# A change to a kernel

A Trainium2 kernel in Tile. Each change is traced through the code before it is run; then its result is given, and at the end why.

## The inputs

From the reference program:

~~~python
kernel_name = 'mk_macaron_d2_jaxref_r8_f4e529'
~~~

The reference program's inputs, by name, type and shape:

~~~text
L0_attn_x: float32 [8, 256, 128]
L0_attn_W_dq: float32 [128, 32]
L0_attn_W_uq: float32 [32, 128]
L0_attn_W_dkv: float32 [128, 32]
L0_attn_W_uk: float32 [32, 128]
L0_attn_W_uv: float32 [32, 128]
L0_attn_W_o: float32 [128, 128]
L0_ffn_norm_weight: float32 [128]
L0_ffn_router_weight: float32 [8, 128]
L0_ffn_gate_up_weight: float32 [8, 704, 128]
L0_ffn_down_weight: float32 [8, 128, 352]
L0_ffn_residual_alpha: float32 []
L1_attn_gate_W: float32 [1152, 128]
L1_attn_value_W: float32 [128, 128]
L1_attn_gamma: float32 [128]
L1_attn_beta: float32 [128]
L1_ffn_W_r: float32 [128, 128]
L1_ffn_W_k: float32 [128, 128]
L1_ffn_W_v: float32 [128, 128]
L1_ffn_mu_r: float32 [128]
L1_ffn_mu_k: float32 [128]
~~~

## The kernel

This version passes the check below. Parts that the changes do not touch are left out, as marked.

~~~python
from contextlib import ExitStack
import concourse.bass as bass
import concourse.tile as tile
from concourse import mybir
from concourse.masks import make_identity
from concourse._compat import with_exitstack
F32 = mybir.dt.float32
BF16 = mybir.dt.bfloat16
F16 = mybir.dt.float16
I32 = mybir.dt.int32
U32 = mybir.dt.uint32
AF = mybir.ActivationFunctionType
ALU = mybir.AluOpType
AX = mybir.AxisListType
PSUM = bass.MemoryType.PSUM
DRAM = bass.MemoryType.DRAM
P = 128
NG = 4
GT = 4
S = 256
E = 8
HID = 352
NT = NG * GT
NH2 = 2
HT = NT // NH2
NS = 23
HC = (0, 128, 224)
ROUND = float(3 * 2**22)
NH = 16
DK = 8
DC = 32
SHIFTS = (0, -32, -16, -4, -1, 1, 4, 16, 32)
PAD = 32
# ... lines 34 to 42 stand in the diff
    ps = ctx.enter_context(tc.tile_pool(name="ps", bufs=8, space=PSUM))
    def ctile(name, shape, dtype=F32):
        return const.tile(shape, dtype, tag=name, name=name)
# ... lines 46 to 100 stand in the diff
    nc.gpsimd.memset(before, 1.0)
    nc.gpsimd.affine_select(
        out=before, in_=before, compare_op=ALU.is_gt, fill=0.0, base=0,
        pattern=[[1, P]], channel_multiplier=-1,
# ... lines 105 to 107 left out
    same_e = ctile("same_e", [P, E], BF16)
# ... lines 109 to 116 left out
        pattern=[[E, HT], [0, E]], channel_multiplier=-1,
    )
    iota_r = ctile("iota_r", [P, P], F16)
    nc.gpsimd.iota(
        iota_r, pattern=[[1, P]], base=0, channel_multiplier=0, allow_small_or_imprecise_dtypes=True
    )
    iota_t = ctile("iota_t", [P, NS])
    nc.gpsimd.iota(
        iota_t, pattern=[[1, NS]], base=0, channel_multiplier=0, allow_small_or_imprecise_dtypes=True
    )
    iota_e = ctile("iota_e", [P, E])
    nc.gpsimd.iota(
        iota_e, pattern=[[1, E]], base=0, channel_multiplier=0, allow_small_or_imprecise_dtypes=True
    )
    tok1 = ctile("tok1", [P, HT])
    nc.gpsimd.iota(
        tok1, pattern=[[P, HT]], base=1, channel_multiplier=1, allow_small_or_imprecise_dtypes=True
    )
    minus_half = ctile("minus_half", [P, 2 * HT])
    nc.gpsimd.memset(minus_half, -0.5)
    euler = ctile("euler", [P, HT])
# ... lines 138 to 158 stand in the diff
        st = wk.tile([P, GT, 6], F32, tag="st", name="st", bufs=3)
        mv = wk.tile([P, GT, 2], F32, tag="mv", name="mv", bufs=3)
        for t in range(GT):
            nc.vector.bn_stats(st[:, t, :], src[:, t, :])
        for t in range(GT):
            nc.vector.bn_aggr(mv[:, t, :], st[:, t, :])
        n = 2 if moe else 1
        vv = wk.tile([P, n, GT], F32, tag=f"vv{n}", name="vv", bufs=3)
# ... lines 167 to 171 left out
        rs = wk.tile([P, n, GT], F32, tag=f"rs{n}", name="rs", bufs=3)
# ... lines 173 to 176 left out
    def normalise(dst, src, mv, rs, k=0):
# ... lines 178 to 182 left out
    def transposed(src, n=GT):
        pt = bank([P, GT, P], "pt")
        for t in range(n):
            nc.tensor.transpose(pt[:, t, :], src[:, t, :], ident)
        return pt
    def layer_norm_T(g):
        mv, rs = stats(x[g])
        y = wk.tile([P, GT, P], F32, tag="y", name="y")
        normalise(y, x[g], mv, rs)
        return transposed(y)
    def moe_layer(n):
        r = {
            "rows": [
                dram.tile([HT * P, P], F32, name=f"rows{n}{h}", tag=f"rows{n}{h}")
                for h in range(NH2)
            ],
# ... lines 199 to 271 stand in the diff
        hs = slice(HT * h, HT * h + HT)
        top, which = r["top"][:, hs, :], r["which"][:, hs, :]
        wf = wk.tile([P, 2, HT, 1], F32, tag="wf", name="wf")
        nc.vector.tensor_copy(wf, which[:, :, 0:2].rearrange("p t c -> p c t").unsqueeze(3))
        shape = [P, 2, HT, E]
        oh = wk.tile(shape, F32, tag="oh", name="oh")
        nc.vector.tensor_tensor(
            oh, wf.to_broadcast(shape), iota_e.unsqueeze(1).unsqueeze(1).to_broadcast(shape),
            ALU.is_equal,
        )
        m = wk.tile([P, HT * E], BF16, tag="m", name="m")
# ... lines 283 to 292 stand in the diff
        nc.tensor.matmul(flat, lhsT=before, rhs=m, start=True, stop=False)
# ... lines 294 to 309 stand in the diff
        nc.vector.tensor_scalar(nt, nt, ROUND, ROUND, ALU.add, ALU.subtract)
        end = wk.tile([P, E], F32, tag="end", name="end")
        nc.vector.tensor_tensor_scan(end, one8, nt, 0.0, ALU.mult, ALU.add)
        base = wk.tile([P, E], F32, tag="base", name="base")
        nc.vector.tensor_tensor(base, end, nt, ALU.subtract)
        nc.vector.tensor_scalar(base, base, float(P), None, ALU.mult)
        slot = wk.tile([P, HT, E], F32, tag="slot", name="slot")
# ... lines 317 to 329 left out
        row = wk.tile([P, 2 * HT], F32, tag="row", name="row")
# ... lines 331 to 334 left out
        nc.vector.tensor_tensor(
            hit, iota_t.unsqueeze(1).to_broadcast(wide), tl.unsqueeze(2).to_broadcast(wide),
            ALU.is_equal,
        )
        val = wk.tile(wide, F16, tag="val", name="val", bufs=1)
        for c in range(2):
            cs = slice(HT * c, HT * c + HT)
            nc.vector.tensor_tensor(
# ... lines 343 to 358 stand in the diff
            end[0:1, 0 : E - 1].unsqueeze(1).to_broadcast([1, NS, E - 1]), ALU.is_ge,
        )
# ... lines 361 to 383 stand in the diff
                i = i0 + j
                nc.gpsimd.indirect_dma_start(
# ... lines 386 to 483 stand in the diff
            if gc < 4:
# ... lines 485 to 499 stand in the diff
    BLOCKS = ((0, 0), (1, 0), (1, 1))
# ... lines 501 to 514 stand in the diff
            kT = now["wk"].tile([P, 4, GT * P], F32, tag="kT", name="kT")
            for b in range(2):
                seq[2 * g + b].update(cT=cT, qT=qT, kT=kT, va=va[g % 2], t=2 * b)
        def heads_in(g, h2):
            cT, qT, kT = (seq[2 * g][n] for n in ("cT", "qT", "kT"))
# ... lines 520 to 543 left out
        def batch(units):
            work = []
            for kind, n in units:
                i, k = divmod(n, 6)
                for j in (2 * (k % 2), 2 * (k % 2) + 1):
                    work.append((kind, i, k // 2, j, bank([P, 4, P], "sc")))
            for kind, i, block, j, sc in work:
                q, k = BLOCKS[block]
                if q == k:
                    mask = mask_q if kind == "max" else mask_k
                    nc.tensor.matmul(sc, lhsT=ident_b, rhs=mask, start=True, stop=False)
            for hg in range(4):
                for kind, i, block, j, sc in work:
                    q, k = BLOCKS[block]
                    r = slice(32 * j, 32 * j + 32)
                    qs = seq[i]["qT"][r, hg, bass.ts(seq[i]["t"] + q, P)]
                    ks = seq[i]["kT"][r, hg, bass.ts(seq[i]["t"] + k, P)]
                    lhsT, rhs = (qs, ks) if kind == "max" else (ks, qs)
                    nc.tensor.matmul(
                        sc[:, hg, :], lhsT=lhsT, rhs=rhs, start=(q != k),
                        stop=(q != k or hg == 3),
                    )
            for kind, i, block, j, sc in work:
                if kind == "max":
                    if block == 0:
                        dst = mpad[i % 2][0][:, :, j, DK]
                    else:
                        if "tmp" not in seq[i]:
                            seq[i]["tmp"] = wk.tile([P, 2, 4, 4], F32, tag="mtmp", name="mtmp")
                        dst = seq[i]["tmp"][:, block - 1, j, :]
                    nc.vector.tensor_reduce(out=dst, in_=sc, axis=AX.X, op=ALU.max, negate=True)
                else:
                    if block not in seq[i]:
# ... lines 577 to 588 stand in the diff
            dst = seq[i]["qT"][:, :, bass.ts(seq[i]["t"] + q, P)]
            nc.vector.tensor_tensor(dst, dst, pm, ALU.add)
        def values(i, q):
            po = bank([P, 4, P], "po")
            for hg in range(4):
                for k in range(q + 1):
                    for j in range(4):
                        nc.tensor.matmul(
                            po[32 * j : 32 * j + 32, hg, :],
                            lhsT=seq[i]["va"][:, seq[i]["t"] + k, 4 * hg + j, :],
                            rhs=seq[i][q + k][:, j, hg, :], start=(k == 0), stop=(k == q),
                        )
# ... lines 601 to 610 stand in the diff
                seq[i]["o"][:, q, :].rearrange("p (h j d) -> p h j d", h=4, d=DK),
                pa[:, :, :, 0:DK], ri.to_broadcast([P, 4, 4, DK]), ALU.mult,
            )
        def turn_out(i):
            pt = transposed(seq[i]["o"], 2)
            oT = wk.tile([P, 2, P], F32, tag="oT", name="oT")
            nc.scalar.copy(oT, pt[:, 0:2, :])
            seq[i]["oT"] = oT
        def add_out(i):
            pr = bank([P, 2, P], "pr")
            for q in range(2):
                nc.tensor.matmul(
                    pr[:, q, :], lhsT=seq[i]["oT"][:, q, :], rhs=wo, start=True, stop=True
                )
            dst = x[i // 2][:, seq[i]["t"] : seq[i]["t"] + 2, :]
            nc.vector.tensor_tensor(dst, dst, pr, ALU.add)
        follow = {}
# ... lines 628 to 683 stand in the diff
        nc.gpsimd.memset(yT[:, :, 0:1], 0.0)
        nc.scalar.copy(yT[:, :, 1 : S + 1], pt.rearrange("p (b t) d -> p b (t d)", b=2))
        cur, prev = yT[:, :, 1 : S + 1], yT[:, :, 0:S]
        df = now["wk"].tile([P, 2, S], F32, tag="w5", name="df")
        nc.gpsimd.tensor_tensor(df, cur, prev, ALU.subtract)
        xk = wk.tile([P, 2, S], F32, tag="xk", name="xk")
        nc.vector.scalar_tensor_tensor(xk, df, mu_k, prev, ALU.mult, ALU.add)
        xr = now["wk"].tile([P, 2, S], F32, tag="xr", name="xr")
# ... lines 692 to 700 left out
        rk = now["wk"].tile([P, GT * P], F32, tag="w1", name="rk", bufs=3)
        nc.scalar.activation(rk, pk, AF.Relu)
        ka = now["wk"].tile([P, GT * P], F32, tag="w2", name="ka")
        nc.gpsimd.tensor_tensor(ka, rk, rk, ALU.mult)
        r = now["wk"].tile([P, GT, P], F32, tag="w4", name="r")
# ... lines 706 to 709 left out
        rv = now["wk"].tile([P, GT, P], F32, tag="w3", name="rv")
# ... lines 711 to 716 left out
        pt = layer_norm_T(g)
        yT = wk.tile([P, GT * P], F32, tag="nT", name="yT", bufs=3)
        nc.scalar.copy(yT, pt.rearrange("p t d -> p (t d)"))
        return yT
    def shift_body(g, yT):
# ... lines 722 to 725 left out
        vT = now["wk"].tile([P, 2, S + 2 * PAD], F32, tag="w6", name="vT")
# ... lines 727 to 730 left out
        for n, s in enumerate(SHIFTS):
# ... lines 732 to 736 left out
            gs = now["wk"].tile([P, 2, S], F32, tag="w1", name="gs", bufs=3)
# ... lines 738 to 741 left out
            if on not in acc:
                acc[on] = now["wk"].tile([P, 2, S], F32, tag="w4" if on == "vector" else "w5", name=f"acc_{on}")
                eng.tensor_tensor(acc[on], gs, shifted, ALU.mult)
            else:
                pd = now["wk"].tile([P, 2, S], F32, tag="w2" if on == "vector" else "w3", name=f"pd_{on}")
# ... lines 747 to 749 left out
        po = bank([P, GT, P], "po")
        flat = acc["vector"].rearrange("p b s -> p (b s)")
        for t in range(GT):
            nc.tensor.transpose(po[:, t, :], flat[:, bass.ts(t, P)], ident)
        mv, rs = stats(po)
        z = wk.tile([P, GT, P], F32, tag="y", name="z")
        normalise(z, po, mv, rs)
        shape = [P, GT, P]
# ... lines 758 to 800 stand in the diff
            if 2 < i + 1 < len(todo):
                if i + 1 == NG - 1:
# ... lines 803 to 811 stand in the diff
    import numpy as np
    import concourse.bacc as bacc
# ... lines 814 to 841 stand in the diff
    for name, v in host.items():
        v = np.ascontiguousarray(v)
        arrays[f"in_{name}"] = v
        args[name] = nc.dram_tensor(
            f"in_{name}", v.shape, mybir.dt.from_np(v.dtype), kind="ExternalInput"
        ).ap()
    out = nc.dram_tensor("out_0", (NG * GT * P, P), F32, kind="ExternalOutput").ap()
# ... lines 849 to 852 left out
~~~

## The check

Each version is built for the chip and then run in the instruction-level simulator with its race detector on. The run must end, and the outputs must be finite and agree with the reference within bounds. A version can fail by a data race, a semaphore race, a deadlock, NaN or inf, wrong values, a read of memory that it has not written, or a refusal by the build. The simulator fills memory that was never written with NaN and refuses most reads of bytes that still belong to an earlier tile. Tile gives a tile its slot at its first write; tiles of one tag take their slots in the order in which the code first writes them, while other ready work may be reordered; a deadlock over slots is found when the kernel is built.

## Change 1, to the kernel above

~~~diff
--- before.py
+++ after.py
@@ -34,9 +34,33 @@
 NEG = -1e30
 LN_EPS = 1e-5
 RMS_EPS = 1e-6
+class InOrder:
+    def __init__(self, tc, engine):
+        self.tc, self.engine, self.last, self.on = tc, engine, None, True
+    def __getattr__(self, name):
+        do = getattr(self.engine, name)
+        def issue(*args, **kw):
+            ins = do(*args, **kw)
+            if self.on:
+                self.tc.keep_in_program_order(ins)
+            self.last = ins
+            return ins
+        return issue
+    def value_load(self, *args, **kw):
+        with self.tc.issue_after(self.last.ins):
+            return self.engine.value_load(*args, **kw)
+class Engines:
+    def __init__(self, tc):
+        self.nc = tc.nc
+        self.all = []
+        for name in ("tensor", "vector", "scalar", "gpsimd", "sync"):
+            setattr(self, name, InOrder(tc, getattr(tc.nc, name)))
+            self.all.append(getattr(self, name))
+    def __getattr__(self, name):
+        return getattr(self.nc, name)
 @with_exitstack
 def tile_macaron(ctx: ExitStack, tc: tile.TileContext, a: dict, out: bass.AP):
-    nc = tc.nc
+    nc = Engines(tc)
     const = ctx.enter_context(tc.tile_pool(name="const", bufs=1))
     wk = ctx.enter_context(tc.tile_pool(name="wk", bufs=2))
     dram = ctx.enter_context(tc.tile_pool(name="dram", bufs=1, space=DRAM))
@@ -46,55 +70,40 @@
     x = [ctile(f"x{g}", [P, GT, P]) for g in range(NG)]
     xv = a["x"].rearrange("(g t p) d -> g p t d", p=P, t=GT)
     nc.sync.dma_start(out=x[0], in_=xv[0])
-    norm_w = ctile("norm_w", [P, 1])
-    nc.scalar.dma_start(out=norm_w, in_=a["norm_w"])
-    router = ctile("router", [P, E])
-    nc.scalar.dma_start(out=router, in_=a["routerT"])
-    ha = ctile("ha", [P, 1])
-    nc.scalar.dma_start(out=ha, in_=a["alpha"].partition_broadcast(P))
+    few = ctile("few", [P, E + 4])
+    nc.scalar.dma_start(out=few, in_=a["few"])
+    router, norm_w, ha = few[:, 0:E], few[:, E : E + 1], few[:, E + 1 : E + 2]
+    mu_r, mu_k = few[:, E + 2 : E + 3], few[:, E + 3 : E + 4]
+    nc.sync.dma_start(out=x[1], in_=xv[1])
     gu = ctile("gu", [P, E, 2 * HID])
     dw = ctile("dw", [P, E, len(HC), P])
     nc.vector.memset(dw[0:32, :, 2, :], 0.0)
-    for g in range(1, NG):
+    half = E // 2
+    nc.sync.dma_start(out=gu[:, 0:half, :], in_=a["guT"][:, 0:half, :])
+    nc.sync.dma_start(out=dw[:, :, 0:2, :], in_=a["dwT"][:, :, 0:2, :])
+    nc.sync.dma_start(out=dw[32:P, :, 2, :], in_=a["dwT"][32:P, :, 2, :])
+    nc.sync.dma_start(out=gu[:, half:E, :], in_=a["guT"][:, half:E, :])
+    for g in range(2, NG):
         nc.sync.dma_start(out=x[g], in_=xv[g])
-    for e in range(E):
-        nc.sync.dma_start(out=gu[:, e, :], in_=a["guT"][e])
-        nc.scalar.dma_start(
-            out=dw[:, e, 0:2, :], in_=a["dwT"][e, 0:256, :].rearrange("(c p) d -> p c d", p=P)
-        )
-        nc.scalar.dma_start(out=dw[32:P, e, 2, :], in_=a["dwT"][e, 256:352, :])
-    wd = ctile("wd", [P, 2, 2 * DC])
-    for k in range(2):
-        nc.sync.dma_start(out=wd[:, k, 0:DC], in_=a["W_dq"])
-        nc.sync.dma_start(out=wd[:, k, DC : 2 * DC], in_=a["W_dkv"])
-    wu = ctile("wu", [P, P])
-    for k in range(2):
-        nc.sync.dma_start(out=wu[2 * DC * k : 2 * DC * k + DC, :], in_=a["W_uq"])
-        nc.sync.dma_start(out=wu[2 * DC * k + DC : 2 * DC * (k + 1), :], in_=a["W_uk"])
-    wuv = ctile("wuv", [2 * DC, P])
-    nc.sync.dma_start(out=wuv[DC : 2 * DC, :], in_=a["W_uv"])
-    wo = ctile("wo", [P, P])
-    nc.sync.dma_start(out=wo, in_=a["W_o"])
-    wr = ctile("wr", [P, P])
-    nc.sync.dma_start(out=wr, in_=a["WrT"])
-    wkk = ctile("wkk", [P, P])
-    nc.sync.dma_start(out=wkk, in_=a["WkT"])
-    wv = ctile("wv", [P, P])
-    nc.sync.dma_start(out=wv, in_=a["WvT"])
-    mu_r = ctile("mu_r", [P, 1])
-    nc.sync.dma_start(out=mu_r, in_=a["mu_r"])
-    mu_k = ctile("mu_k", [P, 1])
-    nc.sync.dma_start(out=mu_k, in_=a["mu_k"])
-    vw = ctile("vw", [P, P])
-    nc.sync.dma_start(out=vw, in_=a["valueT"])
-    gw = ctile("gw", [P, len(SHIFTS) * P])
-    nc.sync.dma_start(out=gw, in_=a["gateT"])
+    parts = {}
+    width = 0
+    for name, n in (
+        ("wd", 4 * DC), ("wup", 4 * P), ("wuv", P), ("wo", P), ("wr", P), ("wkk", P), ("wv", P),
+        ("vw", P), ("gw", len(SHIFTS) * P),
+    ):
+        parts[name] = slice(width, width + n)
+        width += n
+    rest = ctile("rest", [P, width])
+    wd, wup, wuv, wo, wr, wkk, wv, vw, gw = (rest[:, c] for c in parts.values())
+    wup = wup.rearrange("p (h r) -> p h r", r=32)
     gamma = ctile("gamma", [P, P])
-    nc.sync.dma_start(out=gamma, in_=a["gamma"].partition_broadcast(P))
     beta = ctile("beta", [P, P])
-    nc.sync.dma_start(out=beta, in_=a["beta"].partition_broadcast(P))
+    def load_rest():
+        nc.sync.dma_start(out=rest, in_=a["rest"])
+        nc.sync.dma_start(out=gamma, in_=a["gamma"].partition_broadcast(P))
+        nc.sync.dma_start(out=beta, in_=a["beta"].partition_broadcast(P))
     ident = ctile("ident", [P, P])
-    make_identity(nc, ident)
+    make_identity(tc.nc, ident)
     ident_b = ctile("ident_b", [P, P], BF16)
     nc.vector.tensor_copy(ident_b, ident)
     before = ctile("before", [P, P], BF16)
@@ -138,21 +147,36 @@
     nc.gpsimd.memset(euler, 2.718281828459045)
     one8 = ctile("one8", [P, E])
     nc.vector.memset(one8, 1.0)
-    onerow = ctile("onerow", [P, 1])
-    nc.vector.tensor_reduce(
-        out=onerow, in_=ident.rearrange("p (j r) -> p j r", r=32)[:, :, DK], axis=AX.X, op=ALU.add
-    )
     nc.vector.tensor_scalar(ha, ha, -0.5, 2.0, ALU.max, ALU.min)
     nc.vector.tensor_scalar(ha, ha, 0.5, None, ALU.mult)
+    spare = ctile("spare", [P, 1])
+    nc.scalar.activation(spare, one8[:, 0:1], AF.Silu)
+    onerow = ctile("onerow", [P, 1])
     mask_q = ctile("mask_q", [P, 4, P], BF16)
     mask_k = ctile("mask_k", [P, 4, P], BF16)
-    wup = ctile("wup", [P, NH, 32])
     va = [ctile(f"va{k}", [P, GT, NH, 32]) for k in range(2)]
     mpad = [[ctile(f"mpad{b}{q}", [P, 4, 4, 32]) for q in range(2)] for b in range(2)]
+    def later_constants():
+        nc.vector.tensor_reduce(
+            out=onerow, in_=ident.rearrange("p (j r) -> p j r", r=32)[:, :, DK], axis=AX.X,
+            op=ALU.add,
+        )
+        for mask, step in ((mask_q, -1), (mask_k, 1)):
+            nc.gpsimd.memset(mask, 0.0)
+            yield
+            nc.gpsimd.affine_select(
+                out=mask, in_=mask, compare_op=ALU.is_ge, fill=NEG, base=0,
+                pattern=[[0, 4], [step, P]], channel_multiplier=-step,
+            )
+            yield
+        for v in va:
+            nc.gpsimd.memset(v[:, :, :, DK:32], 1.0)
+            yield
+        for row in mpad:
+            for m in row:
+                nc.gpsimd.memset(m, 0.0)
+                yield
     now = {}
-    def later(what, *args, **kw):
-        pin(what(*args, **kw))
-    pin = tc.keep_in_program_order
     def bank(shape, name):
         return ps.tile(shape, F32, tag="b", name=name)
     def stats(src, moe=False):
@@ -199,73 +223,68 @@
             "ys": [
                 dram.tile([NS * P, P], F32, name=f"ys{n}{h}", tag=f"ys{n}{h}") for h in range(NH2)
             ],
-            "take": [], "expert": [],
+            "take": [], "expert": [], "ready": set(),
         }
         for name, shape, dtype in (
             ("top", [P, NT, 8], F32), ("which", [P, NT, 8], U32), ("w", [P, NT, 2], F32),
             ("slot", [P, NH2, 2 * HT], U32), ("ab", [P, 2, NT], F32), ("mv", [P, NT, 2], F32),
-            ("rs", [P, NH2, 2, HT], F32), ("nb", [P, NT], F32),
+            ("rs", [P, 2, NT], F32),
         ):
             r[name] = ctile(f"{name}{n}", shape, dtype)
         for h in range(NH2):
             r["take"].append(ctile(f"take{n}{h}", [P, NS], U32))
             r["expert"].append(ctile(f"expert{n}{h}", [1, NS], I32))
         return r
-    def moe_norms(h, r):
-        hs = slice(HT * h, HT * h + HT)
-        mv, rs = r["mv"][:, hs, :], r["rs"][:, h]
-        st = wk.tile([P, HT, 6], F32, tag="st8", name="st", bufs=1)
-        for i in range(HT):
-            nc.vector.bn_stats(st[:, i, :], x[2 * h + i // GT][:, i % GT, :])
-        for i in range(HT):
-            nc.vector.bn_aggr(mv[:, i, :], st[:, i, :])
-        vv = wk.tile([P, 2, HT], F32, tag="vv2", name="vv")
-        nc.vector.tensor_scalar(vv[:, 0, :], mv[:, :, 1], LN_EPS, None, ALU.add)
+    def moe_route(g, r):
+        gs = slice(GT * g, GT * g + GT)
+        mv, rs = r["mv"][:, gs, :], r["rs"][:, 1, gs]
+        st = wk.tile([P, GT, 6], F32, tag="st", name="st", bufs=3)
+        for t in range(GT):
+            nc.vector.bn_stats(st[:, t, :], x[g][:, t, :])
+        yield
+        for t in range(GT):
+            nc.vector.bn_aggr(mv[:, t, :], st[:, t, :])
+        vv = wk.tile([P, GT], F32, tag="vvr", name="vv")
         nc.vector.tensor_scalar(
-            vv[:, 1, :], mv[:, :, 1], 1.0 + RMS_EPS, LN_EPS * RMS_EPS, ALU.mult, ALU.add
-        )
-        nc.gpsimd.tensor_tensor(
-            rs, vv, minus_half.rearrange("p (n t) -> p n t", n=2), ALU.pow
-        )
-        nc.vector.scalar_tensor_tensor(
-            r["nb"][:, hs], mv[:, :, 0], -1.0, rs[:, 1, :], ALU.mult, ALU.mult
-        )
-        nc.vector.tensor_scalar(r["ab"][:, 0, hs], rs[:, 0, :], 0.5, 1.0, ALU.mult, ALU.add)
-        nc.vector.scalar_tensor_tensor(
-            r["ab"][:, 1, hs], mv[:, :, 0], -0.5, rs[:, 0, :], ALU.mult, ALU.mult
-        )
-        yield
-    def moe_route(g, r):
+            vv, mv[:, :, 1], 1.0 + RMS_EPS, LN_EPS * RMS_EPS, ALU.mult, ALU.add
+        )
+        nc.gpsimd.tensor_tensor(rs, vv, minus_half[:, 0:GT], ALU.pow)
+        yield
+        nb = wk.tile([P, GT], F32, tag="nb", name="nb")
+        nc.vector.scalar_tensor_tensor(nb, mv[:, :, 0], -1.0, rs, ALU.mult, ALU.mult)
         n = wk.tile([P, GT, P], F32, tag="y", name="n")
-        for t in range(GT):
-            i = GT * g + t
-            sc = r["rs"][:, g // 2, 1, i % HT : i % HT + 1]
+        for t in (1, 0, 3, 2):
             if t % 2 == 0:
                 nc.vector.tensor_scalar(
-                    n[:, t, :], x[g][:, t, :], r["mv"][:, i, 0:1], sc, ALU.subtract, ALU.mult
+                    n[:, t, :], x[g][:, t, :], mv[:, t, 0:1], rs[:, t : t + 1],
+                    ALU.subtract, ALU.mult,
                 )
             else:
                 nc.scalar.activation(
-                    n[:, t, :], x[g][:, t, :], AF.Identity, bias=r["nb"][:, i : i + 1], scale=sc
+                    n[:, t, :], x[g][:, t, :], AF.Identity, bias=nb[:, t : t + 1],
+                    scale=rs[:, t : t + 1],
                 )
         nc.sync.dma_start(
             out=r["rows"][g // 2].rearrange("(g t p) d -> g p t d", p=P, t=GT)[g % 2], in_=n
         )
         yield
         pt = transposed(n)
-        nT = wk.tile([P, GT * P], F32, tag="nTr", name="nT", bufs=1)
+        nT = wk.tile([P, GT * P], F32, tag="nTr", name="nT", bufs=2)
         nc.scalar.activation(nT, pt.rearrange("p t d -> p (t d)"), AF.Copy, scale=norm_w)
+        yield
         pl = bank([P, GT, E], "pl")
         for t in range(GT):
             nc.tensor.matmul(
                 pl[:, t, :], lhsT=nT[:, bass.ts(t, P)], rhs=router, start=True, stop=True
             )
+        yield
         lg = wk.tile([P, GT, E], F32, tag="lg", name="lg")
         nc.vector.tensor_copy(lg, pl)
-        yield
         for t in range(GT):
             i = GT * g + t
             nc.vector.max(r["top"][:, i, :], lg[:, t, :])
+        for t in range(GT):
+            i = GT * g + t
             nc.vector.max_index(r["which"][:, i, :], r["top"][:, i, :], lg[:, t, :])
         yield
     def moe_plan(h, r):
@@ -283,10 +302,16 @@
         nc.vector.tensor_tensor(
             m.rearrange("p (t e) -> p t e", e=E), oh[:, 0], oh[:, 1], ALU.add
         )
+        dl = wk.tile([P, HT], F32, tag="dl", name="dl")
+        nc.vector.tensor_tensor(dl, top[:, :, 1], top[:, :, 0], ALU.subtract)
+        yield
         pc = bank([HT * E, P], "pc")
         nc.tensor.matmul(pc, lhsT=m, rhs=ones_b, start=True, stop=True)
         sums = wk.tile([HT * E, P], BF16, tag="sums", name="sums")
         nc.scalar.copy(sums, pc)
+        ex = wk.tile([P, HT], F32, tag="ex", name="ex")
+        nc.gpsimd.tensor_tensor(ex, euler, dl, ALU.pow)
+        yield
         pp = bank([P, HT + 1, E], "pp")
         nc.tensor.matmul(pp[:, HT, :], lhsT=sums, rhs=same_e[0 : HT * E], start=True, stop=True)
         flat = pp.rearrange("p t e -> p (t e)")[:, 0 : HT * E]
@@ -294,16 +319,6 @@
         nc.tensor.matmul(
             flat, lhsT=sums, rhs=earlier.rearrange("p t e -> p (t e)"), start=False, stop=True
         )
-        dl = wk.tile([P, HT], F32, tag="dl", name="dl")
-        nc.vector.tensor_tensor(dl, top[:, :, 1], top[:, :, 0], ALU.subtract)
-        ex = wk.tile([P, HT], F32, tag="ex", name="ex")
-        nc.gpsimd.tensor_tensor(ex, euler, dl, ALU.pow)
-        den = wk.tile([P, HT], F32, tag="den", name="den")
-        nc.vector.tensor_scalar(den, ex, 1.0, None, ALU.add)
-        nc.vector.reciprocal(den, den)
-        w = r["w"][:, hs, :]
-        nc.vector.tensor_scalar(w[:, :, 0], den, ha, None, ALU.mult)
-        nc.vector.tensor_tensor(w[:, :, 1], ex, w[:, :, 0], ALU.mult)
         yield
         nt = wk.tile([P, E], F32, tag="nt", name="nt")
         nc.vector.tensor_scalar(nt, pp[:, HT, :], 63.5, 1.0 / P, ALU.add, ALU.mult)
@@ -343,16 +358,21 @@
                 val[:, cs, :], hit[:, cs, :],
                 tok1.unsqueeze(2).to_broadcast([P, HT, NS]), ALU.mult,
             )
+        yield
         pi = bank([P, NS], "pi")
-        for i in range(2 * HT):
-            at = wk.tile([P, P], F16, tag="at", name="at", bufs=4)
-            nc.vector.tensor_scalar(at, iota_r, row[:, i : i + 1], None, ALU.is_equal)
-            nc.tensor.matmul(
-                pi, lhsT=at, rhs=val[:, i, :], start=(i == 0), stop=(i == 2 * HT - 1)
-            )
-            if i % 4 == 3:
+        ats = []
+        for i in range(2 * HT + GT):
+            if i >= GT:
+                nc.tensor.matmul(
+                    pi, lhsT=ats[i - GT], rhs=val[:, i - GT, :], start=(i == GT),
+                    stop=(i == 2 * HT + GT - 1),
+                )
+            if i < 2 * HT:
+                at = wk.tile([P, P], F16, tag="at", name="at", bufs=2 * GT)
+                nc.vector.tensor_scalar(at, iota_r, row[:, i : i + 1], None, ALU.is_equal)
+                ats.append(at)
+            if i % GT == GT - 1:
                 yield
-        nc.vector.tensor_scalar(r["take"][h], pi, -1.0, 0.0, ALU.add, ALU.max)
         le = wk.tile([1, NS, E - 1], F32, tag="le", name="le")
         nc.vector.tensor_tensor(
             le, iota_t[0:1, :].unsqueeze(2).to_broadcast([1, NS, E - 1]),
@@ -361,23 +381,39 @@
         ef = wk.tile([1, NS], F32, tag="ef", name="ef")
         nc.vector.tensor_reduce(out=ef, in_=le, axis=AX.X, op=ALU.add)
         nc.vector.tensor_copy(r["expert"][h], ef)
+        nc.vector.tensor_scalar(r["take"][h], pi, -1.0, 0.0, ALU.add, ALU.max)
+        r["ready"].add(h)
+        yield
         nc.vector.tensor_copy(r["slot"][:, h, :], s)
+        den = wk.tile([P, HT], F32, tag="den", name="den")
+        nc.vector.tensor_scalar(den, ex, 1.0, None, ALU.add)
+        nc.vector.reciprocal(den, den)
+        w = r["w"][:, hs, :]
+        nc.vector.tensor_scalar(w[:, :, 0], den, ha, None, ALU.mult)
+        nc.vector.tensor_tensor(w[:, :, 1], ex, w[:, :, 0], ALU.mult)
+        vl = wk.tile([P, HT], F32, tag="vl", name="vl")
+        nc.vector.tensor_scalar(vl, r["mv"][:, hs, 1], LN_EPS, None, ALU.add)
+        rs = r["rs"][:, 0, hs]
+        nc.gpsimd.tensor_tensor(rs, vl, minus_half[:, 0:HT], ALU.pow)
+        yield
+        nc.vector.tensor_scalar(r["ab"][:, 0, hs], rs, 0.5, 1.0, ALU.mult, ALU.add)
+        nc.vector.scalar_tensor_tensor(
+            r["ab"][:, 1, hs], r["mv"][:, hs, 0], -0.5, rs, ALU.mult, ALU.mult
+        )
         yield
     def moe_half(h, r):
-        yield from moe_norms(h, r)
-        for g in (2 * h, 2 * h + 1):
-            yield from moe_route(g, r)
+        yield from together(moe_route(2 * h, r), moe_route(2 * h + 1, r))
         yield from moe_plan(h, r)
-    def moe_experts(r):
+    def moe_experts(r, sizes, plain):
         held = {}
         tiles = [(h, i) for h in range(NH2) for i in range(NS)]
-        sizes = [[1, 1, 2, 4, 4, 4, 4, 3], [4, 4, 4, 4, 4, 3]]
         batches = [
             (h, sum(sizes[h][:b]), k) for h in range(NH2) for b, k in enumerate(sizes[h])
         ]
-        first = {(h, i): n for n, (h, i, k) in enumerate(batches)}
         last = {(h, i + k - 1): n for n, (h, i, k) in enumerate(batches)}
-        def fetch(n):
+        fetched = []
+        def fetch():
+            n = len(fetched)
             h, i0, k = batches[n]
             xs = wk.tile([P, GT, P], F32, tag="xs", name="xs", bufs=4)
             for j in range(k):
@@ -386,98 +422,107 @@
                     out=xs[:, j, :], out_offset=None, in_=r["rows"][h],
                     in_offset=bass.IndirectOffsetOnAxis(ap=r["take"][h][:, i : i + 1], axis=0),
                 )
-            held[n] = xs
+            fetched.append(xs)
         def ready(n):
             h, i0, k = batches[n]
-            pt = transposed(held[n], k)
+            pt = transposed(fetched[n], k)
             nT = wk.tile([P, GT * P], F32, tag="nT", name="nT", bufs=3)
             nc.scalar.activation(
                 nT[:, : k * P], pt.rearrange("p t d -> p (t d)")[:, : k * P], AF.Copy, scale=norm_w
             )
             for j in range(k):
                 held[h, i0 + j] = nT[:, bass.ts(j, P)]
-        ups = []
-        def up(h, i):
-            nT = held[h, i]
-            with ExitStack() as stack:
-                if len(ups) > 1:
-                    stack.enter_context(tc.issue_after(ups[-2].ins))
-                e = nc.tensor.value_load(r["expert"][h][0:1, i : i + 1], min_val=0, max_val=E - 1)
+        def number(k):
+            h, i = tiles[k]
+            return nc.tensor.value_load(
+                r["expert"][h][0:1, i : i + 1], min_val=0, max_val=E - 1
+            )
+        def up(k, e):
+            nT = held.pop(tiles[k])
             w = gu[:, bass.ds(e, 1), :].rearrange("p o h -> p (o h)")
             pg = bank([P, HID], "pg")
             nc.tensor.matmul(pg, lhsT=nT, rhs=w[:, 0:HID], start=True, stop=True)
             pu = bank([P, HID], "pu")
-            ups.append(
-                nc.tensor.matmul(pu, lhsT=nT, rhs=w[:, HID : 2 * HID], start=True, stop=True)
-            )
+            nc.tensor.matmul(pu, lhsT=nT, rhs=w[:, HID : 2 * HID], start=True, stop=True)
             sg = wk.tile([P, HID], F32, tag="sg", name="sg")
-            nc.scalar.activation(sg, pg, AF.Silu)
             hid = wk.tile([P, HID], F32, tag="hid", name="hid")
-            nc.vector.tensor_tensor(hid, sg, pu, ALU.mult)
-            return e, hid
-        def turn(e, hid):
+            if k < plain:
+                nc.scalar.activation(sg, pg, AF.Tanh, scale=0.5)
+                nc.vector.scalar_tensor_tensor(sg, sg, 1.0, pg, ALU.add, ALU.mult)
+                nc.vector.scalar_tensor_tensor(hid, sg, 0.5, pu, ALU.mult, ALU.mult)
+            else:
+                nc.scalar.activation(sg, pg, AF.Silu)
+                nc.vector.tensor_tensor(hid, sg, pu, ALU.mult)
+            return hid
+        def turn(hid):
             ph = bank([P, len(HC), P], "ph")
             for c, c0 in enumerate(HC):
                 nc.tensor.transpose(ph[:, c, :], hid[:, c0 : c0 + P], ident)
             hT = wk.tile([P, len(HC), P], F32, tag="hT", name="hT")
             nc.scalar.copy(hT, ph)
-            return e, hT
-        def down(h, i, e, hT):
+            return hT
+        def down(e, hT):
             po = bank([P, P], "po")
             w = dw[:, bass.ds(e, 1), :, :].rearrange("p o c d -> p (o c) d")
             for c in range(len(HC)):
                 nc.tensor.matmul(
                     po, lhsT=hT[:, c, :], rhs=w[:, c, :], start=(c == 0), stop=(c == len(HC) - 1)
                 )
+            return po
+        def store(k, po):
+            h, i = tiles[k]
             ys = wk.tile([P, P], F32, tag="ys", name="ys", bufs=4)
             nc.vector.tensor_copy(ys, po)
             nc.sync.dma_start(out=r["ys"][h][i * P : (i + 1) * P, :], in_=ys)
         def begin():
-            fetch(0)
-            fetch(1)
-            fetch(2)
-            yield
+            for _ in range(4):
+                fetch()
             ready(0)
             yield
-        def work(beside):
-            upped, turned = {}, {}
-            for k in range(len(tiles) + 2):
-                if k < len(tiles):
-                    h, i = tiles[k]
-                    n = first.get((h, i))
-                    if n is not None and n + 3 < len(batches):
-                        if batches[n + 3][:2] == (1, 0):
-                            run(beside[0])
-                        fetch(n + 3)
-                    n = last.get((h, i))
-                    if n is not None and n + 1 < len(batches):
-                        ready(n + 1)
-                    upped[k] = up(h, i)
-                if 0 <= k - 1 < len(tiles):
-                    turned[k - 1] = turn(*upped.pop(k - 1))
-                if k - 2 >= 0:
-                    down(*tiles[k - 2], *turned.pop(k - 2))
-                if k < len(tiles) and (h == 0 or (i >= 2 and i % 4 != 3)):
-                    next(beside[h], None)
-                yield
-            for b in beside:
-                run(b)
-        return begin(), work
-    def moe_back(h, r, lag):
+        numbers, upped, turned = {}, {}, {}
+        def step(k, beside=()):
+            if k < len(tiles):
+                if k not in numbers:
+                    numbers[k] = number(k)
+                n = last.get(tiles[k])
+                if n is not None and n + 1 < len(batches):
+                    while len(fetched) < n + 2:
+                        fetch()
+                    ready(n + 1)
+                upped[k] = up(k, numbers[k])
+                if k + 1 < len(tiles) and tiles[k + 1][0] in r["ready"]:
+                    numbers[k + 1] = number(k + 1)
+                if n is not None:
+                    while len(fetched) < min(n + 5, len(batches)) and (
+                        batches[len(fetched)][0] in r["ready"]
+                    ):
+                        fetch()
+            if 0 <= k - 1 < len(tiles):
+                turned[k - 1] = turn(upped.pop(k - 1))
+            po = None
+            if k - 2 >= 0:
+                po = down(numbers.pop(k - 2), turned.pop(k - 2))
+            for work, n in beside:
+                for _ in range(n):
+                    next(work, None)
+            if po is not None:
+                store(k - 2, po)
+        return begin(), step
+    def moe_back(h, r, lag=4):
         due = []
         def weighted(g, c, back):
             for t in range(GT):
                 if c == 0:
                     i = GT * g + t
-                    pin(nc.scalar.activation(
+                    nc.scalar.activation(
                         x[g][:, t, :], x[g][:, t, :], AF.Identity,
                         bias=r["ab"][:, 1, i : i + 1], scale=r["ab"][:, 0, i : i + 1],
-                    ))
+                    )
             for t in range(GT):
-                pin(nc.vector.scalar_tensor_tensor(
+                nc.vector.scalar_tensor_tensor(
                     x[g][:, t, :], back[:, t, :], r["w"][:, GT * g + t, c : c + 1], x[g][:, t, :],
                     ALU.mult, ALU.add,
-                ))
+                )
         for k in range(2 * 2 * GT + lag):
             gc, t = divmod(k, GT)
             g, c = 2 * h + gc // 2, gc % 2
@@ -485,15 +530,23 @@
                 if t == 0:
                     back = wk.tile([P, GT, P], F32, tag="back", name="back", bufs=2)
                 at = HT * c + GT * (g % 2) + t
-                pin(nc.gpsimd.indirect_dma_start(
+                nc.gpsimd.indirect_dma_start(
                     out=back[:, t, :], out_offset=None, in_=r["ys"][h],
                     in_offset=bass.IndirectOffsetOnAxis(ap=r["slot"][:, h, at : at + 1], axis=0),
-                ))
+                )
                 if t == GT - 1:
                     due.append((k + lag, g, c, back))
-            if due and due[0][0] == k:
+            if due and due[0][0] <= k:
                 weighted(*due.pop(0)[1:])
             yield
+    def together(*works):
+        works = list(works)
+        while works:
+            for work in list(works):
+                if next(work, run) is run:
+                    works.remove(work)
+                else:
+                    yield
     def run(work):
         for _ in work:
             pass
@@ -501,14 +554,38 @@
     def attention():
         LAG = 7
         seq = [{} for _ in range(2 * NG)]
-        def norm_in(g):
-            pt = layer_norm_T(g)
+        into = [{} for _ in range(NG)]
+        def in_stats(g):
+            st = wk.tile([P, GT, 6], F32, tag="st", name="st", bufs=3)
+            for t in range(GT):
+                nc.vector.bn_stats(st[:, t, :], x[g][:, t, :])
+            into[g]["st"] = st
+        def in_power(g):
+            mv = wk.tile([P, GT, 2], F32, tag="mv", name="mv", bufs=3)
+            for t in range(GT):
+                nc.vector.bn_aggr(mv[:, t, :], into[g]["st"][:, t, :])
+            vv = wk.tile([P, GT], F32, tag="vva", name="vv")
+            nc.vector.tensor_scalar(vv, mv[:, :, 1], LN_EPS, None, ALU.add)
+            rs = wk.tile([P, GT], F32, tag="rsa", name="rs")
+            nc.gpsimd.tensor_tensor(rs, vv, minus_half[:, 0:GT], ALU.pow)
+            into[g].update(mv=mv, rs=rs)
+        def in_norm(g):
+            mv, rs = into[g]["mv"], into[g]["rs"]
+            y = wk.tile([P, GT, P], F32, tag="y", name="y")
+            for t in range(GT):
+                nc.vector.tensor_scalar(
+                    y[:, t, :], x[g][:, t, :], mv[:, t, 0:1], rs[:, t : t + 1],
+                    ALU.subtract, ALU.mult,
+                )
+            into[g]["y"] = y
+        def in_turn(g):
+            pt = transposed(into[g]["y"])
             yT = wk.tile([P, GT * P], F32, tag="nT", name="yT", bufs=3)
             nc.scalar.copy(yT, pt.rearrange("p t d -> p (t d)"))
+            into[g]["yT"] = yT
+        def in_down(g):
             pc = bank([P, GT * P], "pc")
-            nc.tensor.matmul(
-                pc, lhsT=wd.rearrange("p k c -> p (k c)"), rhs=yT, start=True, stop=True
-            )
+            nc.tensor.matmul(pc, lhsT=wd, rhs=into[g]["yT"], start=True, stop=True)
             cT = wk.tile([P, GT * P], F32, tag="xk", name="cT")
             nc.scalar.copy(cT, pc)
             qT = now["wk"].tile([P, 4, GT * P], F32, tag="qT", name="qT")
@@ -577,12 +654,14 @@
                         seq[i][block] = now["wk"].tile([P, 4, 4, P], F32, tag="ep", name="ep", bufs=4)
                     nc.scalar.activation(seq[i][block][:, j], sc, AF.Exp, scale=DK ** -0.5)
         def greatest(i, q):
-            m = mpad[i % 2][q]
             if q == 1:
                 tmp = seq[i]["tmp"]
                 nc.vector.tensor_tensor(
-                    m[:, :, :, DK].rearrange("p h j -> p j h"), tmp[:, 0], tmp[:, 1], ALU.min
-                )
+                    mpad[i % 2][q][:, :, :, DK].rearrange("p h j -> p j h"), tmp[:, 0], tmp[:, 1],
+                    ALU.min,
+                )
+        def put_greatest(i, q):
+            m = mpad[i % 2][q]
             pm = bank([P, 4, P], "pm")
             for hg in range(4):
                 nc.tensor.transpose(pm[:, hg, :], m[:, hg].rearrange("p j r -> p (j r)"), ident)
@@ -601,10 +680,12 @@
             av = wk.tile([P, 4, P], F32, tag="av", name="av")
             nc.scalar.copy(av, po)
             seq[i]["av"] = av
+        def turn_values(i, q):
+            seq[i]["pa"] = transposed(seq[i]["av"])
         def divide(i, q):
             if q == 0:
                 seq[i]["o"] = wk.tile([P, 2, P], F32, tag="o", name="o")
-            pa = transposed(seq[i]["av"]).rearrange("p h (j r) -> p h j r", r=32)
+            pa = seq[i]["pa"].rearrange("p h (j r) -> p h j r", r=32)
             ri = wk.tile([P, 4, 4, 1], F32, tag="rden", name="rden")
             nc.vector.reciprocal(ri, pa[:, :, :, DK : DK + 1])
             nc.vector.tensor_tensor(
@@ -628,56 +709,57 @@
         def after(kind, n, delay, what, *args):
             follow.setdefault((kind, n), []).append((delay, what, args))
         for i in range(2 * NG):
-            after("max", 6 * i + 1, 1, greatest, i, 0)
-            after("max", 6 * i + 5, 1, greatest, i, 1)
-            after("exp", 6 * i + 1, 1, values, i, 0)
-            after("exp", 6 * i + 1, 2, divide, i, 0)
-            after("exp", 6 * i + 5, 1, values, i, 1)
-            after("exp", 6 * i + 5, 2, divide, i, 1)
-            after("exp", 6 * i + 5, 3, turn_out, i)
-            after("exp", 6 * i + 5, 4, add_out, i)
+            for q, last in ((0, 6 * i + 1), (1, 6 * i + 5)):
+                after("max", last, 1, greatest, i, q)
+                after("max", last, 2, put_greatest, i, q)
+                after("exp", last, 1, values, i, q)
+                after("exp", last, 2, turn_values, i, q)
+                after("exp", last, 3, divide, i, q)
+            after("exp", last, 4, turn_out, i)
+            after("exp", last, 5, add_out, i)
         for g in range(1, NG):
-            after("max", 12 * g - 8, 0, norm_in, g)
-            after("max", 12 * g - 5, 0, heads_in, g, 0)
-            after("max", 12 * g - 4, 0, heads_in, g, 1)
-            after("max", 12 * g - 3, 0, values_in, g)
+            n = 12 * (g - 1)
+            after("max", n, 0, in_stats, g)
+            after("max", n + 1, 0, in_power, g)
+            after("max", n + 3, 0, in_norm, g)
+            after("max", n + 4, 0, in_turn, g)
+            after("max", n + 5, 0, in_down, g)
+            after("max", n + 7, 0, heads_in, g, 0)
+            after("max", n + 8, 0, heads_in, g, 1)
+            after("max", n + 9, 0, values_in, g)
         N = 12 * NG
-        batches = [[("max", n), ("max", n + 1)] for n in range(0, LAG - 1, 2)]
-        batches.append([("max", LAG - 1)])
+        batches = [[("max", n)] for n in range(LAG)]
         batches += [[("max", n), ("exp", n - LAG)] for n in range(LAG, N)]
-        batches.append([("exp", N - LAG)])
-        batches += [[("exp", n), ("exp", n + 1)] for n in range(N - LAG + 1, N, 2)]
+        batches += [[("exp", n)] for n in range(N - LAG, N)]
         def begin():
-            norm_in(0)
-            yield
+            for what in (in_stats, in_power, None, in_norm, in_turn, in_down):
+                if what is not None:
+                    what(0)
+                yield
             heads_in(0, 0)
             yield
             heads_in(0, 1)
+            yield
             values_in(0)
             yield
-        def work(add, then):
-            due = []
-            k = 0
-            while k < len(batches) or due:
-                units = batches[k] if k < len(batches) else []
-                batch(units)
-                for unit in units:
-                    due += [[d, what, args] for d, what, args in follow.get(unit, ())]
-                ready = [d for d in due if d[0] <= 0]
-                due = [d for d in due if d[0] > 0]
-                for d in due:
-                    d[0] -= 1
-                for _, what, args in ready:
-                    what(*args)
-                    if what is add_out and args[0] == NG - 1:
-                        run(add)
-                        add = then
-                next(add, None)
-                if k < len(batches) // 2:
-                    next(add, None)
-                k += 1
-            run(add)
-        return begin(), work
+        due, added = [], set()
+        def step(k):
+            units = batches[k] if k < len(batches) else []
+            if not units and not due:
+                return False
+            batch(units)
+            for unit in units:
+                due.extend([d, what, args] for d, what, args in follow.get(unit, ()))
+            ready = [d for d in due if d[0] <= 0]
+            due[:] = [d for d in due if d[0] > 0]
+            for d in due:
+                d[0] -= 1
+            for _, what, args in ready:
+                what(*args)
+                if what is add_out:
+                    added.add(args[0])
+            return True
+        return begin(), step, added, LAG
     def mix_prep(g):
         pt = layer_norm_T(g)
         yT = now["wk"].tile([P, 2, S + 1], F32, tag="w6", name="yTs")
@@ -758,43 +840,73 @@
         nc.gpsimd.tensor_tensor(x[g], x[g], beta.unsqueeze(1).to_broadcast(shape), ALU.add)
         nc.vector.tensor_tensor(z, z, gamma.unsqueeze(1).to_broadcast(shape), ALU.mult)
         nc.vector.tensor_tensor(x[g], x[g], z, ALU.add)
-    def both(*works):
-        for work in works:
-            yield from work
     r0, r1 = moe_layer(0), moe_layer(1)
     with tc.tile_pool(name="wka", bufs=2) as own:
         now["wk"] = own
         run(moe_half(0, r0))
-        begin, experts = moe_experts(r0)
+        load_rest()
+        begin, tile_step = moe_experts(r0, [[1, 1, 2, 4, 4, 4, 4, 3], [4, 4, 4, 4, 4, 3]], 0)
         run(begin)
-        later(nc.gpsimd.memset, mask_q, 0.0)
-        later(
-            nc.gpsimd.affine_select, out=mask_q, in_=mask_q, compare_op=ALU.is_ge, fill=NEG, base=0,
-            pattern=[[0, 4], [-1, P]], channel_multiplier=1,
-        )
-        later(nc.gpsimd.memset, mask_k, 0.0)
-        later(
-            nc.gpsimd.affine_select, out=mask_k, in_=mask_k, compare_op=ALU.is_ge, fill=NEG, base=0,
-            pattern=[[0, 4], [1, P]], channel_multiplier=-1,
-        )
-        later(nc.gpsimd.memset, wup, 0.0)
-        nc.vector.tensor_copy(wup[:, :, 0:DK], wu.rearrange("p (h d) -> p h d", d=DK))
-        for v in va:
-            later(nc.gpsimd.memset, v[:, :, :, DK:32], 1.0)
-        for row in mpad:
-            for m in row:
-                later(nc.gpsimd.memset, m, 0.0)
-        begin, attend = attention()
-        run(experts([moe_half(1, r0), both(moe_back(0, r0, 4), begin)]))
-        begin, experts = moe_experts(r1)
-        attend(moe_back(1, r0, 6), both(moe_half(0, r1), begin))
-        run(experts([moe_half(1, r1), moe_back(0, r1, 4)]))
+        route = moe_half(1, r0)
+        constants = later_constants()
+        back = moe_back(0, r0)
+        begin, attend, added, lag = attention()
+        at = 0
+        for k in range(2 * NS + 2):
+            i = k - NS
+            if i < 0:
+                if 1 not in r0["ready"]:
+                    beside = [(route, 1 + k % 2)]
+                else:
+                    beside = [(route, 1), (constants, 2)]
+            elif i < 3:
+                beside = [(route, 1), (constants, 2)]
+            else:
+                beside = [(back, 2), (begin, 1 if i > 9 else 0)]
+            tile_step(k, beside)
+            if i > 18 and at < lag:
+                attend(at)
+                at += 1
+        back = moe_back(1, r0)
+        route = moe_half(0, r1)
+        begin, tile_step = moe_experts(r1, [[4, 4, 4, 4, 4, 3], [4, 4, 4, 4, 4, 3]], 10)
+        k = 0
+        begun = None
+        while attend(at):
+            for _ in range(3):
+                next(back, None)
+            if {0, 1, 2, 3} <= added:
+                if 0 not in r1["ready"]:
+                    for _ in range(1 + at % 2):
+                        next(route, None)
+                elif begun is None:
+                    run(route)
+                    run(begin)
+                    begun = at
+                elif at > begun + 1:
+                    tile_step(k)
+                    k += 1
+            at += 1
+        route = moe_half(1, r1)
+        back = moe_back(0, r1)
+        for k in range(k, 2 * NS + 2):
+            i = k - NS
+            if i < 0:
+                tile_step(k, [(route, 1 + k % 2)])
+            elif i < 3:
+                tile_step(k, [(route, 1)])
+            else:
+                tile_step(k, [(back, 2)])
+    for engine in nc.all:
+        engine.on = False
     with tc.tile_pool(name="wkt", bufs=2) as own:
         now["wk"] = own
-        back = moe_back(1, r1, 8)
+        back = moe_back(1, r1, 6)
         todo = [(mix_prep, mix_body, g) for g in range(NG)]
         todo += [(shift_prep, shift_body, g) for g in range(NG)]
         todo += [(mix_prep, mix_out, g) for g in range(NG)]
+        for _ in range(16):
+            next(back)
         ready = [todo[0][0](0), todo[1][0](1)]
         for i, (_, body, g) in enumerate(todo):
             prepared = ready.pop(0)
@@ -803,9 +915,6 @@
                     run(back)
                 ready.append(todo[i + 1][0](todo[i + 1][2]))
             body(g, prepared)
-            if i < NG - 1:
-                for _ in range(8):
-                    next(back, None)
             if i == 1:
                 ready.append(todo[2][0](2))
 def kernel(**inputs):
@@ -814,28 +923,37 @@
     from concourse.bass_utils import run_bass_kernel_spmd
     def given(name):
         return np.asarray(inputs[name])
+    x = given("L0_attn_x")
+    guT = given("L0_ffn_gate_up_weight").transpose(2, 0, 1)
+    down = given("L0_ffn_down_weight").transpose(2, 0, 1)
+    dwT = np.zeros((P, E, len(HC), P), down.dtype)
+    for c, c0 in enumerate(HC):
+        dwT[:, :, c, :] = down[c0 : c0 + P]
+    up = np.zeros((4, DC, NH, 32), x.dtype)
+    for k, name in enumerate(("W_uq", "W_uk")):
+        up[k::2, :, :, :DK] = given("L0_attn_" + name).reshape(DC, NH, DK)
+    values = np.zeros((P, P), x.dtype)
+    values[DC : 2 * DC] = given("L0_attn_W_uv")
+    few = np.zeros((P, E + 4), x.dtype)
+    few[:, 0:E] = given("L0_ffn_router_weight").T
+    few[:, E] = given("L0_ffn_norm_weight")
+    few[:, E + 1] = given("L0_ffn_residual_alpha")
+    few[:, E + 2] = given("L1_ffn_mu_r")
+    few[:, E + 3] = given("L1_ffn_mu_k")
     host = {
-        "x": given("L0_attn_x").reshape(-1, P),
-        "W_dq": given("L0_attn_W_dq"),
-        "W_dkv": given("L0_attn_W_dkv"),
-        "W_uq": given("L0_attn_W_uq"),
-        "W_uk": given("L0_attn_W_uk"),
-        "W_uv": given("L0_attn_W_uv"),
-        "W_o": given("L0_attn_W_o"),
-        "norm_w": given("L0_ffn_norm_weight").reshape(P, 1),
-        "routerT": given("L0_ffn_router_weight").T,
-        "guT": given("L0_ffn_gate_up_weight").transpose(0, 2, 1),
-        "dwT": given("L0_ffn_down_weight").transpose(0, 2, 1),
-        "alpha": given("L0_ffn_residual_alpha").reshape(1),
-        "gateT": given("L1_attn_gate_W").T,
-        "valueT": given("L1_attn_value_W").T,
+        "x": x.reshape(-1, P),
+        "few": few,
+        "guT": guT,
+        "dwT": dwT,
+        "rest": np.concatenate(
+            [given("L0_attn_W_dq"), given("L0_attn_W_dkv")] * 2
+            + [up.reshape(P, NH * 32), values, given("L0_attn_W_o"), given("L1_ffn_W_r").T,
+               given("L1_ffn_W_k").T, given("L1_ffn_W_v").T, given("L1_attn_value_W").T,
+               given("L1_attn_gate_W").T],
+            axis=1,
+        ),
         "gamma": given("L1_attn_gamma"),
         "beta": given("L1_attn_beta"),
-        "WrT": given("L1_ffn_W_r").T,
-        "WkT": given("L1_ffn_W_k").T,
-        "WvT": given("L1_ffn_W_v").T,
-        "mu_r": given("L1_ffn_mu_r").reshape(P, 1),
-        "mu_k": given("L1_ffn_mu_k").reshape(P, 1),
     }
     nc = bacc.Bacc("TRN2", target_bir_lowering=False, num_devices=1)
     arrays, args = {}, {}
~~~

### Trace

1. The diff in order:
- `InOrder` and `Engines` keep every instruction in program order per engine until `engine.on = False`.
- Small loads merge into `few`. Weights go into `gu`, `dw` and `rest`; `load_rest` is called after `moe_half(0, r0)`.
- Masks, `va` fills and `mpad` fills become the generator `later_constants`.
- `moe_norms` is dropped. `moe_route` takes its own statistics and gains yields, and `together` interleaves two routes.
- `moe_plan` gains yields, a delayed matmul, `at` with 8 slots and `r["ready"].add(h)`.
- `moe_experts` becomes `step(k, beside)`, with early `number` loads, a readiness test on some fetches and a tanh form of silu for `k < plain`.
- `moe_back` takes lag 4, and 6 in the tail.
- `attention` is split into smaller follow-ups and a `step`.
- The driver is rewritten with hand-paced `next` calls.
- The host packs `few`, `dwT` and `rest`.

2. Packing. Is a column of `rest` misplaced? Device widths are wd 128, wup 512, then seven more entries in the order wuv, wo, wr, wkk, wv, vw, gw. The host concatenates W_dq|W_dkv twice (4·32 = 128), `up` 512, values, W_o, WrT, WkT, WvT, valueT, gateT. The order agrees. `dw` rows 0 to 31 of chunk 2 come from the memset and rows 32 to 127 from the DMA. This closes.

3. Ordered engines and slots. Could a pinned engine wait on a slot that only a later instruction of its own frees?
- `hid` and `hT` have two live tiles across `up(k)`, `turn(k-1)`, `down(k-2)`, against bufs=2.
- `xs`: after `ready(n+1)` the live batches are n+2 to n+4, three of four.
- `at`: `ats[i - GT]` is consumed before `at` i is written, so four of eight are live.
- `back` at lag 4: batch m is consumed at k = 4m+7, and the third tile is first written at 4m+8.
- PSUM in `attend`: four `sc`, one `pa` and at most two `pl` make seven of eight.

No cycle appears.

4. Attention timing. `put_greatest(i, 1)` runs at 6i+7 and the first exp of that q is in batch 6i+9. `values(2g-1, 1)` runs at 12g+7, before `values_in(g+1)` at 12g+9. `qT` of g-1 is last read in batch 12g+6 and the slot is rewritten by `heads_in` at 12g+7. These hold.

5. Tanh form. sg = (tanh(g/2)+1)·g and hid = 0.5·sg·pu equal silu(g)·pu. Each Vector instruction has a single PSUM input, as the Trainium skill's PSUM page requires.

6. Nexts needed until `r["ready"].add(h)`. Each `moe_route` yields 6 times (after bn_stats, pow, the row DMA, nT, pl, and at the end), so `together` yields 12. `moe_plan` yields after `dl`, after `ex`, after the `flat` matmuls and after `val`, which is 4. The loop over 2·8+4 = 20 trips yields at i = 3, 7, 11, 15, 19, which is 5. That gives 21 yields, plus h in lines left out. The segment writing `r["take"][h]` and `r["expert"][h]` runs on next number R = 22+h, with h ≥ 0.

7. First layer. Steps k = 0, 1, 2, … give 1, 2, 1, … nexts, so with h = 0 readiness comes at k = 14, well before k = 22. The extra steps with one next each finish the route. `begin` takes nine nexts at i = 10 to 18, and `attend(0)` starts at i = 19. This closes with margin.

8. Second layer, half 0. exp unit 23 sits in batch 30, and `add_out(3)` has delay 5, so `{0, 1, 2, 3} <= added` first holds at at = 35. From there `range(1 + at % 2)` gives 2, 1, 2, 1, …. After at = 48 that is 21 nexts, and at = 49 brings 23. With h = 0 half 0 is ready at 49, `begun` = 50, and `at > begun + 1` first holds at 52. exp unit 47 is in batch 54, its last follow-up runs at 59, and `attend(60)` returns False. Tile steps run at 52 to 59, so k leaves the loop at 8.

9. Second layer, half 1. Up to step 22 the new `route` advances only through `tile_step(k, [(route, 1 + k % 2)])`. Steps k = 8 to 21 give seven pairs of 1+2, which is 21 nexts. Next 22 comes in the `beside` part of step 22. Is it needed sooner? In step 22, `tiles[22]` = (0, 22) ends batch 5, because the sizes 4,4,4,4,4,3 end at 20+3-1 = 22. So n = 5, and before any `beside` work these lines run:
`while len(fetched) < n + 2:` / `fetch()` / `ready(n + 1)`.
The later prefetch tests `r["ready"]`; this loop does not. Batches 0 to 5 are half 0. Batch 6 is (1, 0, 4) and cannot have been prefetched, since 1 is not in `r1["ready"]`.

10. Could the left-out yields rescue this? Let at = 35+j be the first iteration reaching R. Then `begun` = 36+j and k leaves at 22-j. Steps 22-j to 21 number j and end on an odd k, giving j+ceil(j/2) nexts. The iterations at = 35 to 34+j also number j and begin on an odd value, giving the same j+ceil(j/2). That total is below R by the choice of j. So for any h that still lets half 0 become ready in the attention loop, half 1 is not ready when step 22 fetches. With h = 0, j = 14, and 21 is below 22. The shortfall is independent of unseen lines.

11. What the fetch then reads. `indirect_dma_start` takes `ap=r["take"][h][:, i : i + 1]` with h = 1, i = 0 to 3, in layer r1. That tile has its own tag, `take11`, and its only writer is `nc.vector.tensor_scalar(r["take"][h], pi, ...)` in the plan segment, which comes later in program order. No dependency that Tile draws from the accesses can order the read behind a write that the code has not yet issued. The gather offsets are bytes that nothing has written under that name.

12. Tail. Sixteen nexts at lag 6 complete x[2] at k = 13, and `run(back)` precedes the prep of x[3]. `back` with two slots waits on another engine, and the pinning is off there. No further fault is found.

13. Weighing. The read in step 11 follows from Python control flow, so it occurs on every schedule. Whether the build or the simulator notices it first is less sure, but the fault is a read of unwritten memory. The forecast is a failure by that read.

Verdict before the run: it reads memory that it has not written, or goes out of bounds (chance of passing: 7 in 100).

### Result

The version read memory that it had not written, or went out of bounds.

~~~text
RuntimeError: Attempt to read data for sbuf tensor take11_158 (id: 59) accessed memory that's uninitialized
~~~

## Trying a fix

Steps 9 to 11 found this. Tensor `take11_158` in the message is `r1["take"][1]`, read by batch 6's gather inside `tile_step(22)`; 21 nexts precede it and at least 22 are needed. The repair tried here advances `route` faster on the 14 steps from 8 to 21.

~~~diff
--- before.py
+++ after.py
@@ -893,5 +893,5 @@
             i = k - NS
             if i < 0:
-                tile_step(k, [(route, 1 + k % 2)])
+                tile_step(k, [(route, 2)])
             elif i < 3:
                 tile_step(k, [(route, 1)])
~~~

Steps 8 to 21 now give 28 nexts against 22+h, so with h = 0 the plan is ready in step 18 and the prefetch at step 19 may take batches 6 to 8, three of four `xs` slots. PSUM use beside a tile stays below eight banks. The remaining risk is a second fault in the later tiles or the tail, which the stopped run may not have reached. Chance of passing: 83 in 100.

The patched version passed the check.

The patched version passed, so nothing that the stopped run had left unreached fails this check; it was not run on a chip. The patch cures the fault by having the plan's writes issued before step 22. It gives up only the alternating pace `1 + k % 2`. The loop `while len(fetched) < n + 2:` still has no readiness test, so the order rests on the count: 28 nexts against 22+h, where h is 0 or 1. A larger h, from the lines left out, would let the attention loop run fewer tile steps, so that the steps before 22 would give more than 28 nexts.

## Why change 1 failed

The rule comes from the code and the message: a gather may be issued only after the instruction that writes its offset tile. A dependency that Tile draws from the accesses can only point to a write already issued.

The kernel before the change called `run(beside[0])` before the fetch of the first batch of half 1, so the plan was always complete. The first layer, after the change, starts its alternation at k = 0 and has room to spare.

A chip would be harmed too: the gather would take its row numbers from bytes the plan has not written (not run).

The trace in hindsight. Steps 9 to 11 decided it, and they hold: the unguarded fetch in step 22, one next short with h = 0. Step 10's equality, j + ceil(j/2) on both sides, also holds. Step 6 left the yields of unprinted lines open as h, and step 10 removed that dependence. Step 1 says too much with "every instruction": `InOrder.value_load` only places the load after the engine's last instruction, and `make_identity(tc.nc, ident)` goes past the wrapper. The fault does not turn on this. The result settles step 13's doubt about who notices first: the build went through and the simulator refused the read. The patched version's pass, with only the pace of `route` changed, bears the count out.

To carry over. When a generator that produces an index table is advanced by hand-paced `next` calls, count its yields against the calls made before the first consumer. Check every fetch path for the readiness test, not only the prefetch.
